# A change to a kernel

A Trainium2 kernel in raw Bass. Each change is traced through the code before it is run; then its result is given, and at the end why.

## The inputs

From the reference program:

~~~python
kernel_name = 'mk_dlrm_tower_d1_rec_r8_0fd68d'
~~~

The reference program's inputs, by name, type and shape:

~~~text
dense_ctx: float32 [512, 16]
ids: int32 [512, 32]
tbl_0: float32 [1000, 64]
tbl_1: float32 [1000, 64]
tbl_2: float32 [1000, 64]
tbl_3: float32 [12500, 64]
tbl_4: float32 [125000, 64]
tbl_5: float32 [12500, 64]
tbl_6: float32 [12500, 64]
tbl_7: float32 [1250, 64]
tbl_8: float32 [12500, 64]
tbl_9: float32 [12500, 64]
tbl_10: float32 [12500, 64]
tbl_11: float32 [12500, 64]
tbl_12: float32 [12500, 64]
tbl_13: float32 [12500, 64]
tbl_14: float32 [125000, 64]
tbl_15: float32 [1000, 64]
tbl_16: float32 [1000, 64]
tbl_17: float32 [12500, 64]
tbl_18: float32 [1250, 64]
tbl_19: float32 [12500, 64]
tbl_20: float32 [1250, 64]
tbl_21: float32 [12500, 64]
tbl_22: float32 [12500, 64]
tbl_23: float32 [1250, 64]
tbl_24: float32 [12500, 64]
tbl_25: float32 [1000, 64]
tbl_26: float32 [1000, 64]
tbl_27: float32 [1000, 64]
tbl_28: float32 [1000, 64]
tbl_29: float32 [1000, 64]
tbl_30: float32 [12500, 64]
tbl_31: float32 [12500, 64]
W_top1: float32 [512, 512]
b_top1: float32 [512]
W_top2: float32 [512, 256]
b_top2: float32 [256]
W_top3: float32 [256, 1]
L0_rec_kernel: float32 [64, 496, 64]
~~~

## The kernel

This version passes the check below.

~~~python
import concourse.bass as bass
from concourse import mybir
from contextlib import ExitStack
F32 = mybir.dt.float32
F32R = mybir.dt.float32r
I32 = mybir.dt.int32
MULT = mybir.AluOpType.mult
ADD = mybir.AluOpType.add
SUB = mybir.AluOpType.subtract
IS_EQUAL = mybir.AluOpType.is_equal
NOT_EQUAL = mybir.AluOpType.not_equal
COPY = mybir.ActivationFunctionType.Copy
RELU = mybir.ActivationFunctionType.Relu
P = 128
FEATURES, EMB, BATCH = 32, 64, 512
BTILES = BATCH // P
COUPLES = FEATURES // 2
TABLE_ROWS = (1000, 1000, 1000, 12500, 125000, 12500, 12500, 1250, 12500, 12500, 12500, 12500, 12500, 12500,
              125000, 1000, 1000, 12500, 1250, 12500, 1250, 12500, 12500, 1250, 12500, 1000, 1000, 1000, 1000,
              1000, 12500, 12500)
DUPLICATED = 4
HOT_COUPLES = (0, 2)
GATHERED = tuple(k for k in range(COUPLES) if k not in HOT_COUPLES)
EARLY_FEATURES = [j for j in range(DUPLICATED) if j // 2 in GATHERED]
ITEMS = [("feature", j) for j in EARLY_FEATURES] + [("couple", k) for k in GATHERED if 2 * k >= DUPLICATED]
HOT = 2 * len(HOT_COUPLES)
HOT_ROWS = 1000
HOT_CHUNKS = 8
HOT_PARTS = HOT_ROWS // HOT_CHUNKS
HOT_FEATURES = [n for n in range(FEATURES) if TABLE_ROWS[n] == HOT_ROWS][:HOT]
COLD_FEATURES = [n for n in range(FEATURES) if n not in HOT_FEATURES]
ORDER = [HOT_FEATURES[2 * HOT_COUPLES.index(k) + h] if k in HOT_COUPLES else
         COLD_FEATURES[2 * GATHERED.index(k) + h] for k in range(COUPLES) for h in range(2)]
TILES = [(j, m) for j in range(1, FEATURES) for m in range((j + 1) // 2)]
NTILES = len(TILES)
ROUND = 4
ROUNDS = NTILES // ROUND
STEPS = NTILES // 2
CHUNK = 16
CHUNKS = NTILES // CHUNK
CHUNK_ROUNDS = CHUNK // ROUND
BLOCK_ROUNDS = P // (2 * ROUND)
BLOCKS = ROUNDS // BLOCK_ROUNDS
STRIP = 32
PAIRS = FEATURES * (FEATURES - 1) // 2
DENSE = 16
H1, H2 = 512, 256
H1T, H2T = H1 // P, H2 // P
AHEAD = 6
EARLY = 4
HOT_AHEAD = 0
PRO = "H0 K0 H1 A0 h2 A1 X0 g2 M0 K1 X1 H3 M1 A2 A3"
PROA = "T0 T1 K0 T2 T3 P0 P1 X0 P2 K1 X1 P3"
PROP = "L0 L1 T0 L2 C0 T1 C1 L3"
STEP0 = 2
POOL_FROM = 10
LAG_FROM = 3
TABLE_SLOTS = 4
X_SLOTS = 4
M_SLOTS = 6
HOT_SLOTS = 16
K_SLOTS = 3
PROD_SLOTS = 4
BIL_SLOTS = 3
def first_tile(j):
    return j // 2 * ((j + 1) // 2)
def item_step(n):
    kind, i = ITEMS[n]
    j = i if kind == "feature" else 2 * i
    last = i if kind == "feature" else 2 * i + 1
    slot_free = -(-first_tile(max(0, last - M_SLOTS + 1)) // 2)
    ahead = max(0, first_tile(j) - (EARLY if kind == "feature" else AHEAD)) // 2
    return max(slot_free, ahead, item_step(n - 1) + 1 if n else 0)
def items_of(k):
    return [n for n, (kind, i) in enumerate(ITEMS) if (i // 2 if kind == "feature" else i) == k]
def copies_before(n):
    return sum(kind == "couple" for kind, _ in ITEMS[:n])
def hot_step(k):
    slot_free = -(-first_tile(max(0, 2 * k + 2 - M_SLOTS)) // 2)
    return max(slot_free, (first_tile(2 * k) - HOT_AHEAD) // 2)
def position(f):
    return 2 * HOT_COUPLES[f // 2] + f % 2
def chunk_round(q):
    return max(0, CHUNK_ROUNDS * q - 5)
def high_round(q):
    return max(q > 1, chunk_round(q) - 3)
def z_row(tile, second):
    r = tile // ROUND
    return r // BLOCK_ROUNDS, STRIP * (tile % ROUND) + 2 * (r % BLOCK_ROUNDS) + second
def build(nc, ids, ids_hot, tables, kpairs, dense_rows, w1, b1, w2, b2, w3, out):
    items_at, hot_at, chunks_at, high_at = {}, {}, {}, {}
    for n in range(len(ITEMS)):
        items_at.setdefault(item_step(n), []).append(n)
    for k in HOT_COUPLES:
        hot_at.setdefault(hot_step(k), []).append(k)
    for q in range(CHUNKS):
        chunks_at.setdefault(chunk_round(q), []).append(q)
        high_at.setdefault(high_round(q), []).append(q)
    uses = [("hot", k) for k in HOT_COUPLES] + [("tiles", g) for g in range(STEPS)]
    bil_slot = {use: n % BIL_SLOTS for n, use in enumerate(uses)}
    before = {use: uses[n - BIL_SLOTS] for n, use in enumerate(uses) if n >= BIL_SLOTS}
    ctx = ExitStack()
    with ctx:
        def sb(name, shape, dt=F32):
            return ctx.enter_context(nc.sbuf_tensor(name, shape, dt))
        def sem(name):
            return ctx.enter_context(nc.semaphore(name))
        ids_sb = sb("ids_sb", [P, BTILES, FEATURES], I32)
        x_rows = sb("x_rows", [P, X_SLOTS, BTILES, 2 * EMB])
        hot_row = sb("hot_row", [P, HOT_CHUNKS])
        hot_table = sb("hot_table", [P, TABLE_SLOTS, HOT_CHUNKS, 2, EMB], F32R)
        one_hot = sb("one_hot", [P, HOT_SLOTS - 4, BATCH], F32R)
        ident = sb("ident", [P, P])
        x_t = sb("x_t", [P, COUPLES, BATCH])
        x_split = sb("x_split", [P, 2, 2, BATCH], F32R)
        moving = sb("moving", [P, M_SLOTS, 2, BATCH], F32R)
        k_raw = sb("k_raw", [P, 2, CHUNK // 2 * P])
        k_split = sb("k_split", [P, 2, 2, CHUNK // 2 * P], F32R)
        k_st = sb("k_st", [P, K_SLOTS, CHUNK, P], F32R)
        prod = sb("prod", [P, PROD_SLOTS, 2, BATCH])
        pick = sb("pick", [P, 2 * STRIP - 2])
        late = sb("late", [P, 3, BLOCKS, BATCH])
        z_t = late[:, 0, :, :]
        dense_sb = late[:, 1, :, :]
        w1_sb = late[:, 2, :, :]
        b1_sb = sb("b1_sb", [P, H1T])
        w2_sb = sb("w2_sb", [P, H1T, H2])
        b2_sb = sb("b2_sb", [P, H2T])
        w3_sb = sb("w3_sb", [P, H2T])
        y_sb = sb("y_sb", [1, BATCH])
        early = late[:, :, :, :].rearrange("p a b n -> p (a b) n")
        hot_ids = early[:, 0:HOT, :].bitcast(I32)
        hot_raw = early[:, HOT:2 * HOT, :].rearrange("p f (c e) -> p f c e", e=EMB)
        one_hots = [one_hot[0:HOT_PARTS, i, :] for i in range(HOT_SLOTS - 4)] + [
            x_split[0:HOT_PARTS, i // 2, i % 2, :] for i in range(4)]
        h2_t = prod[:, 0, :, :]
        h1_t = prod[:, 1:3, :, :].rearrange("p a b n -> p (a b) n")
        bil = ctx.enter_context(nc.psum_tensor("bil", [P, BIL_SLOTS, 2, BATCH], F32))
        z_ps = ctx.enter_context(nc.psum_tensor("z_ps", [P, BATCH], F32))
        t_ps = ctx.enter_context(nc.psum_tensor("t_ps", [P, BATCH], F32))
        ids_in = sem("ids_in")
        weights_in = sem("weights_in")
        zeroed = sem("zeroed")
        pick_zeroed = sem("pick_zeroed")
        ident_ready = sem("ident_ready")
        pick_ready = sem("pick_ready")
        gathered = [[sem(f"gathered{i}_{h}") for h in range(2)] for i in range(X_SLOTS)]
        rows_numbered = sem("rows_numbered")
        hot_in = [sem(f"hot_in{f}") for f in range(HOT)]
        hot_high = sem("hot_high")
        hot_low = sem("hot_low")
        hot_made = sem("hot_made")
        hot_used = sem("hot_used")
        hot_added = sem("hot_added")
        hot_ready = sem("hot_ready")
        transposed = sem("transposed")
        x_high = sem("x_high")
        x_low = sem("x_low")
        x_ready = sem("x_ready")
        x_copied = sem("x_copied")
        k_in = [sem(f"k_in{i}") for i in range(2)]
        k_high = sem("k_high")
        k_low = sem("k_low")
        k_low_late = sem("k_low_late")
        k_placed = [sem(f"k_placed{i}") for i in range(K_SLOTS)]
        bil_done = sem("bil_done")
        prod_done = sem("prod_done")
        summed = sem("summed")
        z_copied = sem("z_copied")
        h1_sum = sem("h1_sum")
        h1_ready = sem("h1_ready")
        h2_sum = sem("h2_sum")
        h2_ready = sem("h2_ready")
        y_sum = sem("y_sum")
        y_ready = sem("y_ready")
        y_out = sem("y_out")
        block = ctx.enter_context(nc.Block())
        @block.gpsimd
        def _(pool):
            pool.wait_ge(zeroed, 1)
            nc.gpsimd.affine_select(out=ident[:, :], in_=ident[:, :], compare_op=NOT_EQUAL, fill=1.0,
                                    base=0, pattern=[[-1, P]], channel_multiplier=1).then_inc(ident_ready, 1)
            nc.gpsimd.iota(hot_row[0:HOT_PARTS, :], pattern=[[1, HOT_CHUNKS]], base=0,
                           channel_multiplier=HOT_CHUNKS,
                           allow_small_or_imprecise_dtypes=True).then_inc(rows_numbered, 1)
            pool.wait_ge(ids_in, 16)
            for n, k in enumerate(GATHERED):
                if n >= X_SLOTS:
                    pool.wait_ge(transposed, items_of(GATHERED[n - X_SLOTS])[-1] + 1)
                for half in range(2):
                    for c in range(BTILES):
                        nc.gpsimd.indirect_dma_start(
                            x_rows[:, n % X_SLOTS, c, half * EMB:(half + 1) * EMB], None, tables[2 * k + half],
                            bass.IndirectOffsetOnAxis(ap=ids_sb[:, c, 2 * k + half:2 * k + half + 1], axis=0),
                        ).then_inc(gathered[n % X_SLOTS][half], 16)
            for q in range(POOL_FROM, CHUNKS):
                pool.wait_ge(k_high, q + 1)
                nc.gpsimd.tensor_tensor(k_split[:, q % 2, 1, :], k_raw[:, q % 2, :],
                                        k_split[:, q % 2, 0, :].bitcast(F32), SUB).then_inc(k_low_late, 1)
        @block.sync
        def _(sp):
            sp.dma_start(ids_sb[:, :, :], ids).then_inc(ids_in, 16)
            def load_hot(f):
                sp.dma_start(hot_ids[0:HOT_PARTS, f, :],
                             ids_hot[f:f + 1, :].broadcast_to([HOT_PARTS, BATCH])).then_inc(hot_in[f], 16)
                sp.dma_start(hot_raw[0:HOT_PARTS, f, :, :],
                             tables[position(f)].rearrange("(p c) e -> p c e", c=HOT_CHUNKS)).then_inc(hot_in[f], 16)
            for f in range(HOT):
                load_hot(f)
                if f == 1:
                    sp.dma_start(k_raw[:, 0, :], kpairs[0, :, :]).then_inc(k_in[0], 16)
            sp.dma_start(k_raw[:, 1, :], kpairs[1, :, :]).then_inc(k_in[1], 16)
            half = CHUNK // 2
            for q in range(CHUNKS):
                if q == K_SLOTS:
                    sp.wait_ge(hot_low, HOT)
                    sp.wait_ge(hot_made, HOT_CHUNKS * HOT)
                    for dst, src in ((dense_sb, dense_rows), (w1_sb, w1), (b1_sb[:, :], b1),
                                     (w2_sb[:, :, :], w2), (b2_sb[:, :], b2), (w3_sb[:, :], w3)):
                        sp.dma_start(dst, src).then_inc(weights_in, 16)
                sp.wait_ge(k_high, q + 1)
                if q < POOL_FROM:
                    sp.wait_ge(k_low, q + 1)
                else:
                    sp.wait_ge(k_low_late, q - POOL_FROM + 1)
                if q + 2 < CHUNKS:
                    sp.dma_start(k_raw[:, q % 2, :], kpairs[q + 2, :, :]).then_inc(k_in[q % 2], 16)
                if q >= K_SLOTS:
                    sp.wait_ge(bil_done, (q - K_SLOTS + 1) * CHUNK // 2)
                for tiles in range(2):
                    for part in range(2):
                        sp.dma_start(
                            k_st[part * EMB:(part + 1) * EMB, q % K_SLOTS, tiles * half:(tiles + 1) * half, :].bitcast(F32),
                            k_split[tiles * EMB:(tiles + 1) * EMB, q % 2, part, :].bitcast(F32).rearrange(
                                "p (t n) -> p t n", t=half),
                        ).then_inc(k_placed[q % K_SLOTS], 16)
            sp.wait_ge(y_ready, 1)
            sp.dma_start(out, y_sb[:, :]).then_inc(y_out, 16)
            sp.wait_ge(y_out, 16)
        @block.scalar
        def _(act):
            def split_k(q):
                act.wait_ge(k_in[q % 2], 16 * (q // 2 + 1))
                if q >= 2:
                    act.wait_ge(k_placed[(q - 2) % K_SLOTS], 64 * ((q - 2) // K_SLOTS + 1))
                nc.scalar.activation(k_split[:, q % 2, 0, :], k_raw[:, q % 2, :], COPY).then_inc(k_high, 1)
            def split_table(f):
                act.wait_ge(hot_in[f], 32)
                if f >= TABLE_SLOTS:
                    act.wait_ge(hot_used, HOT_CHUNKS * (f - TABLE_SLOTS + 1))
                nc.scalar.activation(hot_table[0:HOT_PARTS, f % TABLE_SLOTS, :, 0, :], hot_raw[0:HOT_PARTS, f, :, :],
                                     COPY).then_inc(hot_high, 1)
            def wait_for_slot(j):
                last = j - M_SLOTS
                if last >= 0 and first_tile(last + 1) > 0:
                    act.wait_ge(bil_done, (first_tile(last + 1) - 1) // 2 + 1)
                if last >= 0 and last // 2 in HOT_COUPLES:
                    act.wait_ge(hot_added, 2 * HOT_COUPLES.index(last // 2) + last % 2 + 1)
            def prepare_hot(f):
                j = position(f)
                slot = bil_slot["hot", j // 2]
                act.wait_ge(hot_used, HOT_CHUNKS * (f + 1))
                wait_for_slot(j)
                for part in range(2):
                    for copy in range(2):
                        last = nc.scalar.activation(
                            moving[copy * EMB:(copy + 1) * EMB, j % M_SLOTS, part, :],
                            bil[part * EMB:(part + 1) * EMB, slot, f % 2, :], COPY)
                last.then_inc(hot_ready, 1)
            def prepare_feature(n):
                j = ITEMS[n][1]
                rows = slice(j % 2 * EMB, (j % 2 + 1) * EMB)
                act.wait_ge(transposed, n + 1)
                wait_for_slot(j)
                nc.scalar.activation(moving[:, j % M_SLOTS, 0, :], t_ps[:, :], COPY).then_inc(x_high, 1)
                act.wait_ge(x_low, n + 1)
                nc.scalar.activation(x_t[rows, j // 2, :], t_ps[rows, :], COPY).then_inc(x_ready, 1)
            def prepare_couple(n):
                k = ITEMS[n][1]
                act.wait_ge(transposed, n + 1)
                s = n % 2
                if n >= 2 and ITEMS[n - 2][0] == "couple":
                    act.wait_ge(x_copied, 2 * copies_before(n - 2) + 2)
                nc.scalar.activation(x_split[:, s, 0, :], t_ps[:, :], COPY).then_inc(x_high, 1)
                for feature in range(2):
                    wait_for_slot(2 * k + feature)
                    rows = slice(feature * EMB, (feature + 1) * EMB)
                    for part in range(2):
                        if part == 0:
                            act.wait_ge(x_high, n + 1)
                        else:
                            act.wait_ge(x_low, n + 1)
                        for copy in range(2):
                            last = nc.scalar.activation(
                                moving[copy * EMB:(copy + 1) * EMB, (2 * k + feature) % M_SLOTS, part, :],
                                x_split[rows, s, part, :].bitcast(F32), COPY)
                    last.then_inc(x_copied, 1)
                    if feature == 0:
                        nc.scalar.activation(x_t[:, k, :], t_ps[:, :], COPY).then_inc(x_ready, 1)
            ops = {"T": split_table, "K": split_k, "P": prepare_hot, "X": prepare_feature}
            for op in PROA.split():
                ops[op[0]](int(op[1:]))
            for g in range(STEP0, STEPS):
                if g % 2 == 0:
                    for q in high_at.get(g // 2, []):
                        if q > 1:
                            split_k(q)
                for n in items_at.get(g, []):
                    if ITEMS[n][0] == "feature":
                        prepare_feature(n)
                    else:
                        prepare_couple(n)
            act.wait_ge(weights_in, 16 * 6)
            for n in range(H1T):
                act.wait_ge(h1_sum, n + 1)
                nc.scalar.activation(h1_t[:, n, :], bil[:, n // 2, n % 2, :], RELU,
                                     bias=b1_sb[:, n:n + 1]).then_inc(h1_ready, 1)
            for n in range(H2T):
                act.wait_ge(h2_sum, n + 1)
                nc.scalar.activation(h2_t[:, n, :], bil[:, 2, n, :], RELU, bias=b2_sb[:, n:n + 1]).then_inc(h2_ready, 1)
            act.wait_ge(y_sum, 1)
            nc.scalar.activation(y_sb[:, :], t_ps[0:1, :], COPY).then_inc(y_ready, 1)
        @block.vector
        def _(dve):
            nc.vector.memset(ident[:, :], 0.0).then_inc(zeroed, 1)
            nc.vector.memset(pick[:, :], 0.0).then_inc(pick_zeroed, 1)
            dve.wait_ge(pick_zeroed, 1)
            nc.vector.memset(pick[0:EMB, STRIP - 2:STRIP - 1], 1.0)
            nc.vector.memset(pick[EMB:P, STRIP - 1:STRIP], 1.0).then_inc(pick_ready, 1)
            def split_k(q):
                dve.wait_ge(k_high, q + 1)
                nc.vector.tensor_tensor(k_split[:, q % 2, 1, :], k_raw[:, q % 2, :],
                                        k_split[:, q % 2, 0, :].bitcast(F32), SUB).then_inc(k_low, 1)
            def make_hot(f, half=None):
                if half != 1:
                  dve.wait_ge(hot_high, f + 1)
                  nc.vector.tensor_tensor(hot_table[0:HOT_PARTS, f % TABLE_SLOTS, :, 1, :], hot_raw[0:HOT_PARTS, f, :, :],
                                        hot_table[0:HOT_PARTS, f % TABLE_SLOTS, :, 0, :].bitcast(F32), SUB).then_inc(hot_low, 1)
                if f == 0:
                    dve.wait_ge(rows_numbered, 1)
                for c in {None: range(HOT_CHUNKS), 0: range(4), 1: range(4, 8)}[half]:
                    made = f * HOT_CHUNKS + c
                    if made >= HOT_SLOTS:
                        dve.wait_ge(hot_used, made - HOT_SLOTS + 1)
                    nc.vector.tensor_scalar(one_hots[made % HOT_SLOTS], hot_ids[0:HOT_PARTS, f, :],
                                            hot_row[0:HOT_PARTS, c:c + 1], None, IS_EQUAL).then_inc(hot_made, 1)
            def add_hot(f):
                j = position(f)
                rows = slice(j % 2 * EMB, (j % 2 + 1) * EMB)
                dve.wait_ge(hot_ready, f + 1)
                nc.vector.tensor_tensor(x_t[rows, j // 2, :], moving[EMB:P, j % M_SLOTS, 0, :].bitcast(F32),
                                        moving[EMB:P, j % M_SLOTS, 1, :].bitcast(F32), ADD).then_inc(hot_added, 1)
            def split_x(n):
                kind, i = ITEMS[n]
                dve.wait_ge(x_high, n + 1)
                parts = moving[:, i % M_SLOTS, :, :] if kind == "feature" else x_split[:, n % 2, :, :]
                nc.vector.tensor_tensor(parts[:, 1, :], t_ps[:, :], parts[:, 0, :].bitcast(F32),
                                        SUB).then_inc(x_low, 1)
            starts = {first_tile(2 * m + 2) - 1 for m in range(COUPLES)}
            def multiply(g):
                dve.wait_ge(bil_done, g + 1)
                if g >= PROD_SLOTS:
                    dve.wait_ge(summed, (g - PROD_SLOTS) // 2 + 1)
                for tile in (2 * g, 2 * g + 1):
                    m = TILES[tile][1]
                    if tile in starts:
                        if m in GATHERED:
                            dve.wait_ge(x_ready, items_of(m)[-1] + 1)
                        else:
                            dve.wait_ge(hot_added, 2 * HOT_COUPLES.index(m) + 2)
                slot = bil_slot["tiles", g]
                ma, mb = TILES[2 * g][1], TILES[2 * g + 1][1]
                if mb == ma + 1:
                    nc.vector.tensor_tensor(prod[:, g % PROD_SLOTS, :, :], bil[:, slot, :, :],
                                            x_t[:, ma:ma + 2, :], MULT).then_inc(prod_done, 1)
                else:
                    nc.vector.tensor_tensor(prod[:, g % PROD_SLOTS, 0, :], bil[:, slot, 0, :],
                                            x_t[:, ma, :], MULT)
                    nc.vector.tensor_tensor(prod[:, g % PROD_SLOTS, 1, :], bil[:, slot, 1, :],
                                            x_t[:, mb, :], MULT).then_inc(prod_done, 1)
            def finish_block(g):
                dve.wait_ge(summed, BLOCK_ROUNDS * (g + 1))
                if g == 0:
                    dve.wait_ge(weights_in, 16 * 6)
                nc.vector.tensor_tensor(z_t[:, g, :], z_ps[:, :], dense_sb[:, g, :], ADD).then_inc(z_copied, 1)
            ops = {"H": make_hot, "K": split_k, "A": add_hot, "X": split_x, "M": multiply, "h": lambda f: make_hot(f, 0), "g": lambda f: make_hot(f, 1)}
            for op in PRO.split():
                ops[op[0]](int(op[1:]))
            for g in range(STEP0, STEPS):
                if g % 2 == 0:
                    for q in chunks_at.get(g // 2, []):
                        if 1 < q < POOL_FROM:
                            split_k(q)
                for n in items_at.get(g, []):
                    if n < LAG_FROM:
                        split_x(n)
                if g % (2 * BLOCK_ROUNDS) == 2 and g > 2:
                    finish_block(g // (2 * BLOCK_ROUNDS) - 1)
                multiply(g)
                for n in items_at.get(g, []):
                    if n >= LAG_FROM:
                        split_x(n)
            finish_block(BLOCKS - 1)
        @block.tensor
        def _(pe):
            def wait_for_banks(*use):
                kind, n = before.get(use, (None, None))
                if kind == "tiles":
                    pe.wait_ge(prod_done, n + 1)
                if kind == "hot":
                    pe.wait_ge(hot_ready, 2 * HOT_COUPLES.index(n) + 2)
            def look_up(f):
                pe.wait_ge(hot_low, f + 1)
                slot = bil_slot["hot", HOT_COUPLES[f // 2]]
                if f % 2 == 0:
                    wait_for_banks("hot", HOT_COUPLES[f // 2])
                for c in range(HOT_CHUNKS):
                    made = f * HOT_CHUNKS + c
                    pe.wait_ge(hot_made, made + 1)
                    nc.tensor.matmul(
                        bil[:, slot, f % 2, :], hot_table[0:HOT_PARTS, f % TABLE_SLOTS, c, :, :].rearrange("p a e -> p (a e)"),
                        one_hots[made % HOT_SLOTS], start=(c == 0), stop=(c == HOT_CHUNKS - 1),
                    ).then_inc(hot_used, 1)
            def transpose(n):
                kind, i = ITEMS[n]
                k = i // 2 if kind == "feature" else i
                slot = GATHERED.index(k) % X_SLOTS
                for half in [i % 2] if kind == "feature" else [0, 1]:
                    pe.wait_ge(gathered[slot][half], 16 * BTILES * (GATHERED.index(k) // X_SLOTS + 1))
                if n >= 1:
                    pe.wait_ge(x_ready, n)
                for c in range(BTILES):
                    if kind == "feature":
                        for copy in range(2):
                            last = nc.tensor.matmul(
                                t_ps[copy * EMB:(copy + 1) * EMB, c * P:(c + 1) * P],
                                x_rows[:, slot, c, i % 2 * EMB:(i % 2 + 1) * EMB], ident[:, :],
                                tile_position=(0, copy * EMB))
                    else:
                        last = nc.tensor.transpose(t_ps[:, c * P:(c + 1) * P], x_rows[:, slot, c, :], ident[:, :])
                last.then_inc(transposed, 1)
            def contract(g):
                slot = bil_slot["tiles", g]
                wait_for_banks("tiles", g)
                for t in range(2):
                    tile = 2 * g + t
                    j = TILES[tile][0]
                    for part in range(2):
                        last = nc.tensor.matmul(
                            bil[:, slot, t, :], k_st[:, tile // CHUNK % K_SLOTS, tile % CHUNK, :],
                            moving[:, j % M_SLOTS, part, :], start=(part == 0), stop=(part == 1))
                last.then_inc(bil_done, 1)
            def step(g):
                if g % (CHUNK // 2) == 0:
                    q = g // (CHUNK // 2)
                    pe.wait_ge(k_placed[q % K_SLOTS], 64 * (q // K_SLOTS + 1))
                for j in sorted({TILES[2 * g][0], TILES[2 * g + 1][0]}):
                    if first_tile(j) >= 2 * g:
                        if j // 2 in HOT_COUPLES:
                            pe.wait_ge(hot_ready, 2 * HOT_COUPLES.index(j // 2) + j % 2 + 1)
                        elif j < DUPLICATED:
                            pe.wait_ge(x_low, ITEMS.index(("feature", j)) + 1)
                        else:
                            pe.wait_ge(x_copied, 2 * copies_before(ITEMS.index(("couple", j // 2))) + j % 2 + 1)
                contract(g)
            def sum_round(r):
                g, s = r // BLOCK_ROUNDS, r % BLOCK_ROUNDS
                pe.wait_ge(prod_done, 2 * r + 2)
                if s == 0 and g >= 1:
                    pe.wait_ge(z_copied, g)
                for c in range(ROUND):
                    last = nc.tensor.matmul(
                        z_ps[c * STRIP:(c + 1) * STRIP, :],
                        pick[:, STRIP - 2 - 2 * s:2 * STRIP - 2 - 2 * s],
                        prod[:, (2 * r + c // 2) % PROD_SLOTS, c % 2, :],
                        start=(s == 0), stop=(s == BLOCK_ROUNDS - 1), tile_position=(0, c * STRIP))
                last.then_inc(summed, 1)
            pe.wait_ge(ident_ready, 1)
            pe.wait_ge(pick_ready, 1)
            ops = {"L": look_up, "T": transpose, "C": step}
            for op in PROP.split():
                ops[op[0]](int(op[1:]))
            for g in range(STEP0, STEPS):
                r = g // 2
                for n in items_at.get(g, []):
                    transpose(n)
                step(g)
                if g % 2 == 1 and r >= 1:
                    sum_round(r - 1)
            sum_round(ROUNDS - 1)
            pe.wait_ge(weights_in, 16 * 6)
            pe.wait_ge(z_copied, BLOCKS - 1)
            for n in range(H1T):
                cols = slice(n * P, (n + 1) * P)
                for g in range(BLOCKS - 1):
                    nc.tensor.matmul(bil[:, n // 2, n % 2, :], w1_sb[:, g, cols], z_t[:, g, :],
                                     start=(g == 0), stop=False)
            pe.wait_ge(z_copied, BLOCKS)
            for n in range(H1T):
                nc.tensor.matmul(bil[:, n // 2, n % 2, :], w1_sb[:, BLOCKS - 1, n * P:(n + 1) * P],
                                 z_t[:, BLOCKS - 1, :], start=False, stop=True).then_inc(h1_sum, 1)
            for n in range(H1T):
                pe.wait_ge(h1_ready, n + 1)
                for m in range(H2T):
                    last = nc.tensor.matmul(bil[:, 2, m, :], w2_sb[:, n, m * P:(m + 1) * P], h1_t[:, n, :],
                                            start=(n == 0), stop=(n == H1T - 1))
                    if n == H1T - 1:
                        last.then_inc(h2_sum, 1)
            for m in range(H2T):
                pe.wait_ge(h2_ready, m + 1)
                last = nc.tensor.matmul(t_ps[0:1, :], w3_sb[:, m:m + 1], h2_t[:, m, :],
                                        start=(m == 0), stop=(m == H2T - 1))
            last.then_inc(y_sum, 1)
def kernel(**inputs):
    import numpy as np
    import concourse.bacc as bacc
    from concourse.bass_utils import run_bass_kernel_spmd
    first, second = np.triu_indices(FEATURES, k=1)
    number = {(int(i), int(j)): n for n, (i, j) in enumerate(zip(first, second))}
    def pair(tile, h):
        j, m = TILES[tile]
        if 2 * m + h == j:
            return PAIRS, False
        a, b = ORDER[2 * m + h], ORDER[j]
        return number[min(a, b), max(a, b)], b < a
    weight = np.asarray(inputs["L0_rec_kernel"])
    both = np.concatenate([weight.transpose(1, 0, 2), weight.transpose(1, 2, 0), np.zeros((1, EMB, EMB), weight.dtype)])
    pairs = [pair(t, h) for t in range(NTILES) for h in range(2)]
    padded = both[[2 * PAIRS if n == PAIRS else n + PAIRS * turned for n, turned in pairs]].transpose(1, 0, 2)
    kpairs = padded.reshape(EMB, CHUNKS, 2, CHUNK // 2 * P).transpose(1, 2, 0, 3).reshape(
        CHUNKS, P, CHUNK // 2 * P)
    w1 = np.asarray(inputs["W_top1"])
    row_of = np.full((BLOCKS, P), PAIRS)
    for t in range(NTILES):
        for h in range(2):
            row_of[z_row(t, h)] = pair(t, h)[0]
    dense_of = np.full((BLOCKS, P), DENSE)
    paddings = [z_row(t, 1) for t, (j, m) in enumerate(TILES) if 2 * m + 1 == j]
    for d, at in enumerate(paddings):
        row_of[at], dense_of[at] = PAIRS + d, d
    w1_rows = w1[row_of]
    dense = np.asarray(inputs["dense_ctx"]).T
    dense_rows = np.concatenate([dense, np.zeros((1, BATCH), dense.dtype)], axis=0)[dense_of]
    ids = np.asarray(inputs["ids"])[:, ORDER]
    arrays = {
        "ids": ids.reshape(BTILES, P, FEATURES).transpose(1, 0, 2),
        "ids_hot": ids[:, [position(f) for f in range(HOT)]].T,
        **{f"tbl_{n}": np.asarray(inputs[f"tbl_{n}"]) for n in range(FEATURES)},
        "kpairs": kpairs,
        "dense_rows": dense_rows.transpose(1, 0, 2),
        "w1": w1_rows.transpose(1, 0, 2),
        "b1": np.asarray(inputs["b_top1"]).reshape(H1T, P).T,
        "w2": np.asarray(inputs["W_top2"]).reshape(H1T, P, H2).transpose(1, 0, 2),
        "b2": np.asarray(inputs["b_top2"]).reshape(H2T, P).T,
        "w3": np.asarray(inputs["W_top3"]).reshape(H2T, P).T,
    }
    nc = bacc.Bacc("TRN2", target_bir_lowering=False, num_devices=1)
    aps = {}
    for name in list(arrays):
        array = np.ascontiguousarray(arrays.pop(name))
        arrays[name + "_dram"] = array
        aps[name] = nc.dram_tensor(name + "_dram", array.shape, mybir.dt.from_np(array.dtype),
                                   kind="ExternalInput").ap()
    out = nc.dram_tensor("out_dram", (BATCH, 1), F32, kind="ExternalOutput").ap()
    build(nc, aps["ids"], aps["ids_hot"], [aps[f"tbl_{n}"] for n in ORDER], aps["kpairs"], aps["dense_rows"],
          aps["w1"], aps["b1"], aps["w2"], aps["b2"], aps["w3"], out.rearrange("b o -> o b"))
    result = run_bass_kernel_spmd(nc, [arrays], core_ids=[0])
    return result.results[0]["out_dram"]
~~~

## The check

Each version is built for the chip and then run in the instruction-level simulator with its race detector on. The run must end, and the outputs must be finite and agree with the reference within bounds. A version can fail by a data race, a semaphore race, a deadlock, NaN or inf, wrong values, a read of memory that it has not written, or a refusal by the build. The simulator fills memory that was never written with NaN and refuses most reads of bytes that still belong to an earlier tile. The race detector takes semaphore waits and drains, with what follows from them, as order. Queue order serves between TensorE's matmuls and transposes, except in the row-tile case below; on another engine it does not order a compute instruction's write after an earlier compute instruction's read, whatever the distance. It also counts as data races, when nothing orders them, two engines on one PSUM bank and 32-partition quadrant, reads included; two matmuls from different row tiles of one tiling mode into one bank and quadrant; and two Pool instructions in which different Q7 cores both read or both write the same 16 partitions, the cores being counted from each operand's start partition. A wait on an engine's compute instruction covers its earlier compute instructions. Most reads of SBUF or PSUM bytes last written under another tensor's name are refused, padding included.

## Change 1, to the kernel above

~~~diff
--- before.py
+++ after.py
@@ -49,10 +49,10 @@
 AHEAD = 6
 EARLY = 4
 HOT_AHEAD = 0
-PRO = "H0 K0 H1 A0 h2 A1 X0 g2 M0 K1 X1 H3 M1 A2 A3"
-PROA = "T0 T1 K0 T2 T3 P0 P1 X0 P2 K1 X1 P3"
-PROP = "L0 L1 T0 L2 C0 T1 C1 L3"
-STEP0 = 2
+PRO = "H0 K0 H1 A0 h2 A1 X0 g2 h3 X1 M0 g3 K1 M1 A2 A3 X2 M2"
+PROA = "T0 T1 K0 T2 T3 P0 K1 P1 X0 P2 X1 P3 K2 X2"
+PROP = "L0 L1 T0 L2 C0 T1 C1 C2 L3 T2"
+STEP0 = 3
 POOL_FROM = 10
 LAG_FROM = 3
 TABLE_SLOTS = 4
@@ -297,7 +297,7 @@
                     last.then_inc(x_copied, 1)
                     if feature == 0:
                         nc.scalar.activation(x_t[:, k, :], t_ps[:, :], COPY).then_inc(x_ready, 1)
-            ops = {"T": split_table, "K": split_k, "P": prepare_hot, "X": prepare_feature}
+            ops = {"T": split_table, "K": split_k, "P": prepare_hot, "X": lambda n: (prepare_feature if ITEMS[n][0] == "feature" else prepare_couple)(n)}
             for op in PROA.split():
                 ops[op[0]](int(op[1:]))
             for g in range(STEP0, STEPS):
~~~

### Trace

1. The diff, hunk by hunk.
- `PRO` (Vector): splits H3 into h3 and g3, puts X1 before M0, moves K1 later, and appends X2 M2. It touches `one_hots`, `hot_table`, `k_split`, `t_ps`, `x_split`, `bil` and `prod`.
- `PROA` (Scalar): K1 moves ahead of P1, P3 comes after X1, and K2 X2 are appended.
- `PROP` (Tensor): becomes `L0 L1 T0 L2 C0 T1 C1 C2 L3 T2`. It touches `bil`, `t_ps`, `hot_used`, `bil_done` and `transposed`.
- `STEP0`: 2 becomes 3, so all three main loops start at g=3.
- `"X"` in the Scalar ops now picks `prepare_couple` for a couple item.

2. Is the work of the skipped trip g=2 all present? `ITEMS` is feature 2, feature 3, couple 3, couple 4, and so on. `item_step` gives 0, 1, 2, 5, so trip 2 held item 2. `high_round(2)` = max(1, 0) = 1, so Scalar's trip 2 also held `split_k(2)`. `chunk_round(2)` = 3 puts Vector's K2 at g=6, still inside the loop. Scalar has K2 X2, Vector X2 M2, Tensor C2 T2. `sum_round(0)` comes at g=3. Nothing is lost or doubled. Tensor does swap the order: before, L3, T2, C2; now C2, L3, T2.

3. Do the Vector half-table calls stay sound? h3 makes 24..27 and waits `hot_used` 9..12; g3 makes 28..31 and waits 13..16. L0 and L1 supply 16, and both precede everything involved. `hot_high` 4 comes from T3, which has no `hot_used` wait since 3 < `TABLE_SLOTS`. These waits are met.

4. Can Vector X1 ahead of M0 block? X1 waits `x_high` 2, from Scalar X1, which waits `transposed` 2 from T1. T1 follows C0. C0 needs `hot_ready` 2 (P0, P1), `x_low` 1 (Vector X0) and `k_placed[0]` 64 (K0 on both sides); none of these needs M0. T1 also waits `x_ready` 1 from Scalar X0. Scalar P2 stands before X1 and waits `hot_used` 24; L2 precedes C0 and its tables come from h2 g2, both before X1. So this chain moves.

5. Is Scalar K1 before P1 harmful? It waits only `k_in[1]` 16, a load that SP issues without a compute wait. It closes there.

6. What does C2 wait on? `step(2)` covers tiles 4 and 5, both j=4. `first_tile(4)` = 4 >= 4 and 4//2 = 2 is hot, so it waits `hot_ready` 2·1+0+1 = 3. That is P2, reachable after L2. Next `contract(2)` calls `wait_for_banks("tiles", 2)`. `uses` is hot 0, hot 2, tiles 0, tiles 1, tiles 2, so tiles 2 is index 4, slot 4 % 3 = 1, and `before` gives `uses[1]` = ("hot", 2). The branch `pe.wait_ge(hot_ready, 2 * HOT_COUPLES.index(n) + 2)` asks for 4.

7. Who brings `hot_ready` to 4? Only `prepare_hot` increments it, once per call, so the fourth is P3. P3 begins with `act.wait_ge(hot_used, HOT_CHUNKS * (f + 1))` = 32. `hot_used` rises 8 per `look_up`; L0, L1 and L2 give 24, and the last 8 come from L3. In the new `PROP`, L3 stands after C2 on the same Tensor stream. Tensor cannot reach L3 until C2's wait is met, and that wait needs L3. The cycle is C2 → P3 → L3 → C2.

8. Could another increment break it? `hot_used` is raised only in `look_up`, `hot_ready` only in `prepare_hot`. Of the other streams, Vector passes A2 at 3 and stops at A3 (`hot_ready` 4), Scalar stops in P3, and SP stops once K2, which is behind P3, is needed. In the earlier order L3 came before trip 2, so the same wait could be met. The wait itself is warranted: slot 1's second bank holds L3's lookup.

9. Remaining places. Scalar X2 writes `x_split[:, 0]`, which aliases one-hots 28 and 29 read by L3; it waits `transposed` 3, from T2 after L3 in Tensor order, so the reuse is ordered. C1 waits `hot_ready` 2 for slot 0 and `x_low` 2, both met. No unordered pair was found among the operations reached before the stop.

10. Weighing: the cycle holds on every schedule, and no race, build rule or unwritten read was found ahead of it. The forecast is a deadlock, with Tensor at C2 waiting for `hot_ready` 4 and Scalar at P3 waiting for `hot_used` 32.

Verdict before the run: it deadlocks (chance of passing: 2 in 100).

### Result

The version deadlocked.

~~~text
DeadlockException: Deadlock detected!
simulate(): machine quiescent with 21 timeline(s) still parked — deadlock:
  core 0 I-1521: parked on SemWait { wait: SyncWait { sync_type: semaphore, id: 124, ant_name: Some("hot_ready"), wait_mode: sem_ge_imm, wait_value: Some(4), wait_reg: None }, receive_overhead_ns: 29 }
  core 0 I-181: parked on SemWait { wait: SyncWait { sync_type: semaphore, id: 125, ant_name: Some("transposed"), wait_mode: sem_ge_imm, wait_value: Some(3), wait_reg: None }, receive_overhead_ns: 8 }
  core 0 I-444: parked on SemWait { wait: SyncWait { sync_type: semaphore, id: 132, ant_name: Some("k_high"), wait_mode: sem_ge_imm, wait_value: Some(3), wait_reg: None }, receive_overhead_ns: 0 }
  core 0 I-601: parked on SemWait { wait: SyncWait { sync_type: semaphore, id: 122, ant_name: Some("hot_used"), wait_mode: sem_ge_imm, wait_value: Some(32), wait_reg: None }, receive_overhead_ns: 8 }
[cut]
~~~

## Why change 1 failed

Another version passed the same check. Against the failing version:

~~~diff
--- before.py
+++ after.py
@@ -137,6 +137,8 @@
         h1_t = prod[:, 1:3, :, :].rearrange("p a b n -> p (a b) n")
         bil = ctx.enter_context(nc.psum_tensor("bil", [P, BIL_SLOTS, 2, BATCH], F32))
         z_ps = ctx.enter_context(nc.psum_tensor("z_ps", [P, BATCH], F32))
+        def hot_bank(f):
+            return z_ps[:, :] if f == HOT - 1 else bil[:, bil_slot["hot", HOT_COUPLES[f // 2]], f % 2, :]
         t_ps = ctx.enter_context(nc.psum_tensor("t_ps", [P, BATCH], F32))
         ids_in = sem("ids_in")
         weights_in = sem("weights_in")
@@ -258,14 +260,13 @@
                     act.wait_ge(hot_added, 2 * HOT_COUPLES.index(last // 2) + last % 2 + 1)
             def prepare_hot(f):
                 j = position(f)
-                slot = bil_slot["hot", j // 2]
                 act.wait_ge(hot_used, HOT_CHUNKS * (f + 1))
                 wait_for_slot(j)
                 for part in range(2):
                     for copy in range(2):
                         last = nc.scalar.activation(
                             moving[copy * EMB:(copy + 1) * EMB, j % M_SLOTS, part, :],
-                            bil[part * EMB:(part + 1) * EMB, slot, f % 2, :], COPY)
+                            hot_bank(f)[part * EMB:(part + 1) * EMB, :], COPY)
                 last.then_inc(hot_ready, 1)
             def prepare_feature(n):
                 j = ITEMS[n][1]
@@ -408,17 +409,16 @@
                 if kind == "tiles":
                     pe.wait_ge(prod_done, n + 1)
                 if kind == "hot":
-                    pe.wait_ge(hot_ready, 2 * HOT_COUPLES.index(n) + 2)
+                    pe.wait_ge(hot_ready, min(HOT - 1, 2 * HOT_COUPLES.index(n) + 2))
             def look_up(f):
                 pe.wait_ge(hot_low, f + 1)
-                slot = bil_slot["hot", HOT_COUPLES[f // 2]]
                 if f % 2 == 0:
                     wait_for_banks("hot", HOT_COUPLES[f // 2])
                 for c in range(HOT_CHUNKS):
                     made = f * HOT_CHUNKS + c
                     pe.wait_ge(hot_made, made + 1)
                     nc.tensor.matmul(
-                        bil[:, slot, f % 2, :], hot_table[0:HOT_PARTS, f % TABLE_SLOTS, c, :, :].rearrange("p a e -> p (a e)"),
+                        hot_bank(f), hot_table[0:HOT_PARTS, f % TABLE_SLOTS, c, :, :].rearrange("p a e -> p (a e)"),
                         one_hots[made % HOT_SLOTS], start=(c == 0), stop=(c == HOT_CHUNKS - 1),
                     ).then_inc(hot_used, 1)
             def transpose(n):
~~~

The wait that cannot be met is `pe.wait_ge(hot_ready, 2 * HOT_COUPLES.index(n) + 2)`. For tile step 2, `uses` index 4 takes slot 1, and three places earlier stands ("hot", 2), so the wait asks for 4. The message shows `hot_ready` parked at 4. Only `prepare_hot` raises that semaphore, once per call. Its fourth call starts with `act.wait_ge(hot_used, HOT_CHUNKS * (f + 1))`, which is 32, also parked in the message. L0, L1 and L2 give 24; the last 8 come from L3. The new `PROP` puts C2 before L3 on the same Tensor stream, so C2, P3 and L3 wait in a ring. The first kernel had the same wait but ran L3 first.

The repair cures it. `hot_bank(3)` is `z_ps`, so slot 1 holds only L2's lookup, and `min(HOT - 1, ...)` asks for 3, which P2 supplies. `z_ps` is safe to lend: step 3 begins feature 5 and waits `hot_ready` 4 before `sum_round(0)` writes that bank.

The rule comes from the code's semaphore counts and stream order. A chip would hang too: the Trainium skill's page "Debugging Trainium Hangs" lists an unsatisfiable set of semaphore waits as a cause. Not run there.

The trace in hindsight. The forecast was right. Steps 6 and 7 decided it: the wait for 4, the need for 32, and L3 behind C2; recounted, they hold. The message confirms both values, and `k_high` 3 agrees with step 8's account of SP.

Step 9 is false in a detail: "Scalar X2 writes `x_split[:, 0]`, which aliases one-hots 28 and 29". Scalar writes only `x_split[:, s, 0, :]`, one-hot 28; part 1, one-hot 29, is written by Vector's `split_x` after `x_high` 3. The order claimed still follows from the code, but the deadlock comes first, so this run does not test it.

To carry over. When a hand-written issue list moves a consumer of a rotating PSUM slot ahead of another producer on the same queue, compute the slot's previous user and check that the release it waits for does not depend on an instruction now behind it.
